# A change to a kernel

A Trainium2 kernel in raw Bass. Each change is traced through the code before it is run; then its result is given, and at the end why.

## The inputs

From the reference program:

~~~python
kernel_name = 'mk_macaron_d4_jaxref_r8_9ecdd6'
~~~

The reference program's inputs, by name, type and shape:

~~~text
L0_attn_x: float32 [4, 512, 128]
L0_attn_wq: float32 [128, 128]
L0_attn_bq: float32 [128]
L0_attn_wu: float32 [128, 128]
L0_attn_bu: float32 [128]
L0_ffn_router_w: float32 [128, 8]
L0_ffn_w0_kernel: float32 [8, 128, 688]
L0_ffn_w1_kernel: float32 [8, 128, 688]
L0_ffn_wo_kernel: float32 [8, 688, 128]
L1_attn_attention_mask: int32 [4, 512]
L1_attn_Wk: float32 [128, 128]
L1_attn_bk: float32 [128]
L1_attn_Wka: float32 [128, 128]
L1_attn_bka: float32 [128]
L1_attn_Wv: float32 [128, 128]
L1_attn_bv: float32 [128]
L1_attn_gamma: float32 [128]
L1_attn_beta: float32 [128]
L1_ffn_w1_w: float32 [512, 128]
L1_ffn_w1_s: float32 [512]
L1_ffn_w2_w: float32 [512, 128]
L1_ffn_w2_s: float32 [512]
L1_ffn_h1_w: float32 [512, 512]
L1_ffn_h1_s: float32 [512]
L1_ffn_h2_w: float32 [512, 512]
L1_ffn_h2_s: float32 [512]
L1_ffn_w3_w: float32 [128, 512]
L1_ffn_w3_s: float32 [128]
L2_attn_Wq: float32 [128, 128]
L2_attn_bq: float32 [128]
L2_attn_Wk: float32 [128, 128]
L2_attn_bk: float32 [128]
L2_attn_Wv: float32 [128, 128]
L2_attn_bv: float32 [128]
L2_attn_Wo: float32 [128, 128]
L2_attn_bo: float32 [128]
L2_ffn_Wr: float32 [128, 8]
L2_ffn_br: float32 [8]
L2_ffn_W_up: float32 [4, 128, 341]
L2_ffn_b_up: float32 [4, 341]
L2_ffn_W_down: float32 [8, 341, 128]
L2_ffn_b_down: float32 [8, 128]
L3_attn_w_q: float32 [128, 128]
L3_attn_w_k: float32 [128, 128]
L3_attn_w_v: float32 [128, 128]
L3_attn_w_o: float32 [128, 128]
L3_ffn_Wr: float32 [128, 8]
L3_ffn_br: float32 [8]
L3_ffn_W1: float32 [8, 128, 512]
L3_ffn_b1: float32 [8, 512]
L3_ffn_W2: float32 [8, 512, 256]
L3_ffn_b2: float32 [8, 256]
L3_ffn_W3: float32 [8, 256, 128]
L3_ffn_b3: float32 [8, 128]
~~~

## The kernel

This version passes the check below. Parts that the changes do not touch are left out, as marked.

~~~python
from contextlib import ExitStack
import numpy as np
import concourse.bass as bass
from concourse import mybir
ALU = mybir.AluOpType
ACT = mybir.ActivationFunctionType
F32 = mybir.dt.float32
BF16 = mybir.dt.bfloat16
F32R = mybir.dt.float32r
I32 = mybir.dt.int32
U32 = mybir.dt.uint32
X = mybir.AxisListType.X
# ... lines 13 to 62 left out
def build(nc, ins, out):
    ctx = ExitStack()
    with ctx:
        signals = []
        def signal(name):
            signals.append(Signal(ctx.enter_context(nc.semaphore(name))))
# ... lines 69 to 85 left out
        def take(name, n, dt=F32):
# ... lines 87 to 93 left out
            mem["used"].append((a, a + size))
# ... lines 95 to 309 left out
        def l0_ffn(n, pre, prepare):
# ... lines 311 to 343 left out
            tokens = iter([("turn", t) for t in range(NT)])
# ... lines 345 to 349 left out
            def pe(q):
# ... lines 351 to 403 left out
                def place(use):
# ... lines 405 to 407 left out
                    elif b[0] == "turn":
# ... lines 409 to 427 left out
                    elif use[0] == "turn":
# ... lines 429 to 471 left out
            def act(q):
# ... lines 473 to 506 left out
                def place(use):
                    if use[0] == "turn":
# ... lines 509 to 1111 left out
        def l2_ffn(n, pre, prepare):
# ... lines 1113 to 1128 left out
            order = [("up", 0, 0), ("turn", 0, 0), ("up", 0, 1), ("up", 0, 2), ("count", 0, 0), ("up", 1, 0), ("up", 1, 1), ("up", 1, 2)]
            asked = [("count", s, 0) for s in range(1, 16)] + [("back", 0, 0)]
            since = 9.0
            for i in range(16):
                for j in range(4):
                    for item, size in [(("down", i, j), 1.25)] + ([(("up", i + 2, j), 0.7)] if i + 2 < 16 and j < 3 else []):
                        if since > 2.2 and asked:
                            order.append(asked.pop(0))
                            since = 0.0
                        order.append(item)
                        since += size
                order.append(("end", i, 0))
            y_bank = lambda i, p: bank[4 + (2 * i + p) % 4]
            def pe(q):
# ... lines 1143 to 1179 left out
                for s, i, k in order:
                    if s == "count":
                        count(i)
                    elif s == "turn":
# ... lines 1184 to 1194 left out
            def act(q):
# ... lines 1196 to 1212 left out
                for s, i, k in order:
# ... lines 1214 to 1271 left out
            def pool(q):
# ... lines 1273 to 1282 left out
                for s, i, k in order:
# ... lines 1284 to 1787 left out
            rem, parts, full = split_buffers(ebuf, 0, 1792)
            qq, src = take("qq", 8192, BF16), take("ks", 8192, BF16)
            def sp(q):
                e = q.e
                e.dma_start(wq, ins["wqT0"]).then_inc(*pre_in[m % 2].land(m))
                e.dma_start(bcol, ins["L0_attn_bq"].rearrange("(p a) -> p a", a=1)).then_inc(*pre_in[m % 2].land(m))
                e.dma_start(wo, ins["wuT0"]).then_inc(*pre_in[m % 2].land(m))
                e.dma_start(bub, ins["L0_attn_bu"].partition_broadcast(128)).then_inc(*pre_in[m % 2].land(m))
            def pe(q):
                q.wait_ge(*pre_in[m % 2].at(m))
                q.wait_ge(*xt_set.at(m, 0))
                q.e.matmul(bank[7], wq, XT[m % 2][:, 0:512], start=True, stop=True).then_inc(*qk_mm.tick(m, 0))
            def act(q):
                q.wait_ge(*qk_mm.at(m, 0))
                q.e.activation(full, bank[7], ACT.Identity, bias=bcol, scale=1.0).then_inc(*qk_full.tick(m, 0))
                q.wait_ge(*qk_rem.at(m, 0))
                q.e.copy(parts[1], rem).then_inc(*qk_second.tick(m, 0))
                q.wait_ge(*qk_rest.at(m, 0))
                q.e.copy(parts[2], rem).then_inc(*qk_third.tick(m, 0))
            def dve(q):
                e = q.e
                q.wait_ge(*qk_full.at(m, 0))
                e.tensor_copy(parts[0], full).then_inc(*qk_first.tick(m, 0))
                q.wait_ge(*qk_first.now())
                e.tensor_tensor(rem, full, parts[0], ALU.subtract).then_inc(*qk_rem.tick(m, 0))
                q.wait_ge(*qk_second.at(m, 0))
                e.tensor_tensor(rem, rem, parts[1], ALU.subtract).then_inc(*qk_rest.tick(m, 0))
            def late(q):
                q.wait_ge(*qk_third.at(m, 0))
                for j in range(3):
                    q.e.dma_start(ins["scratch"][0, :, 8 * j:8 * j + 8, 0:512], parts[j]).then_inc(*scr_in[0].land(m))
            def issue(q):
                q.wait_ge(*scr_in[0].at(m))
                for j, p0, p1 in KEY_RUNS:
                    load_run(q, 0, 0, key_rows_of(src, j, p0, p1), 0, p0, p1, 0, 4, k_first.land(m, 0))
                load_run(q, 0, 0, qq[0:24, :], 0, 0, 3, 0, 4, q_first.land(m, 0))
            return Pre(sp, (wq, wk, wv, wo, bcol, bub, ebuf, qq, src), pe=pe, act=act, dve=dve, late=late, issue=issue)
        def attention(kind, n, pre, prepare):
            m = n + 1
            xT = XT[n % 2]
            wq, wk, wv, wo, bcol, bub, ebuf, qq0, src = pre.buf
            scale = 128 ** -0.5 if kind == 0 else 8 ** -0.5
            K = 96 + (3 if kind == 0 else 12)
            AHEAD = 15
            ws = [wq] if kind == 0 else [wq, wk]
            pieces = [(qq0 if kind == 0 else take("qq", 8192, BF16), take("kk", 8192, BF16)), (take("qq", 8192, BF16), take("kk", 8192, BF16))]
            rows = ins["key_rows0" if kind == 0 else "key_rows3"]
            scr = ins["scratch"]
            ebuf = take("e", 8192) if ebuf is None else ebuf
            er = [ebuf[:, i * 1024:(i + 1) * 1024] for i in range(8)]
            ve = take("ve", 16 * 16 * 16).rearrange("p (t h m) -> p t h m", t=16, h=16) if kind == 3 else None
            items = [(c, side) for side in range(len(ws)) for c in range(CHUNKS)]
            if kind == 0:
                sbuf = [split_buffers(ebuf, o, 1792) for o in range(0, 4 * 1792, 1792)]
            else:
                whole = [[ebuf[:, o:o + 1024].bitcast(BF16) for o in range(3072 * z, 3072 * z + 3072, 1024)] for z in range(2)]
                sbuf = [(ebuf[:, 6144 + i % 4 * 512:6656 + i % 4 * 512], [z[:, c * 512:(c + 1) * 512] for z in whole[side]], None)
                        for i, (c, side) in enumerate(items)]
            stores = range(len(items)) if kind == 0 else range(2)
            parts0 = [(0, 1), (1, 2), (2, 4)]
            nkb = 1 if kind == 0 else 4
            nmx = 16 * nkb
            mxa = [take("mx", nmx) for _ in range(3)]
            mneg = take("mneg", nmx)
            mpt = [take("mpt", 3 * nmx, BF16) for _ in range(3)]
            vq = [take("vq", 512) for _ in range(2)] if kind == 0 else None
            ot = [take("ot", 512) for _ in range(2)]
            rcs = [take("rc", 16) for _ in range(2)]
            osb = take("osb", NT * 128).rearrange("p (t n) -> p t n", t=NT)
            otr = [take("oT", 512) for _ in range(2)]
            oT3 = ebuf[:, 0:2048]
            nxt = prepare(m)
            first_item = 1 if kind == 0 else 0
            proj = [(s - k, k) for s in range(first_item, len(items) + 4) for k in range(5) if first_item <= s - k < len(items)]
            order = []
            def ahead(i):
                if i < 128:
                    order.append(("a", i // 8, i % 8))
                    if i % 8 == 7:
                        order.append(("split", i // 8, 0))
# ... lines 1868 to 1874 stand in the diff
                t, u = i // 8, i % 8
                if kind == 0 and t > 4 and t % 4 == 1 and u in (0, 2):
                    order.append(("add" if u == 0 else "finish", t // 4 - 1, 0))
                if i % 32 in (8, 14, 20, 26) and i // 32 + 1 < 4:
# ... lines 1879 to 1890 stand in the diff
                    order.append(("values", t + 1, 0))
            order += [("o", 15, 2), ("o", 15, 3)]
            uses_p = [("proj", i) for i, k in proj if k == 0] + ([("v", t) for t in range(NT)] if kind == 3 else [])
            uses_a, uses_m = [], []
            for s, i, u in order:
                if s == "a":
                    uses_a += [("a", i, u, 0), ("a", i, u, 1)]
                elif s == "turn":
                    uses_a += [("turn", i)]
                elif s in ("place", "values", "out"):
                    uses_m += [(s, i, u)]
                elif s == "finish" and i >= 2:
                    uses_m += [("feat", i - 2, 0)]
            place_p, before_p = turns(uses_p, 4)
            place_a, before_a = turns(uses_a, 3)
            before_m = turns(uses_m, 1)[1]
            b_bank = lambda t, u, j: bank[3 + (16 * t + 2 * u + j) % 3]
            b_before = lambda t, u, j: (16 * t + 2 * u + j - 3) // 2
            def queries(z, t, b):
                if kind == 0:
                    o = (t % 4) * 128 + b * 32
                    return z.rearrange("p (c t) -> p c t", c=16)[:, :, o:o + 32]
                o = (t % 4) * 2048 + b * 512
                return z[:, o:o + 512]
            def keys(z, t, b):
                o = ((t % 4) * 4 + b) * 512
                return z[:, o:o + 512]
            def pieces_ready(q, t):
                i = t // 4
                if kind == 0:
                    q.wait_ge(*(q_first if i == 0 else q_load[i % 2]).at(n, i))
                    q.wait_ge(*q_others.at(n))
                    q.wait_ge(*k_set.at(n, i, t % 4))
                else:
                    for first, second, load in ((q_first, q_second, q_load), (k_first, k_second, k_load)):
                        q.wait_ge(*(first if t == 0 else second if t == 1 else load[i % 2]).at(n, i))
            def claim_m(q, use):
                s, i, u = before_m[use] or ("", 0, 0)
                if s == "place":
                    q.wait_ge(*at_mrow.at(n, i, u))
                elif s == "values":
                    q.wait_ge(*at_v.at(n, i))
                elif s == "out":
                    q.wait_ge(*xsum.at(m, i))
                elif s == "feat":
                    q.wait_ge(*xt_set.at(m, i))
                return bank[7]
            def pe(q):
                e = q.e
                def project(i):
                    c, side = items[i]
                    b = before_p["proj", i]
                    if b:
                        q.wait_ge(*(qk_full if kind == 0 else qk_rem).at(n, b[1]))
                    q.wait_ge(*xt_set.at(n, c))
                    q.wait_ge(*pre_in[n % 2].at(n))
                    e.matmul(bank[place_p["proj", i]], ws[side], xT[:, c * 512:(c + 1) * 512], start=True, stop=True).then_inc(*qk_mm.tick(n, i))
                def project_v(t):
                    b = before_p["v", t]
                    q.wait_ge(*(qk_rem if b[0] == "proj" else ve_set).at(n, b[1]))
                    e.matmul(bank[place_p["v", t]][:, 0:128], xT[:, t * 128:(t + 1) * 128], wv, start=True,
                             stop=True).then_inc(*ve_mm.tick(n, t))
                def stage_a(t, u):
                    qq, kk = pieces[(t // 4) % 2]
                    b, half = u // 2, u % 2
                    pieces_ready(q, t)
                    for j in range(2):
                        p = bank[place_a["a", t, u, j]]
                        f = before_a["a", t, u, j]
                        if f:
                            q.wait_ge(*(at_max if f[0] == "a" else at_oT).at(n, *f[1:]))
                        qt = 2 * half + j
                        l, r = (keys(kk[0:72], t, b), queries(qq[0:72], t, b)) if kind == 0 else (
                            queries(qq[0:72], t, b), keys(kk[0:72], t, b))
                        e.matmul(p, l[:, qt * 128:(qt + 1) * 128], r, start=True, stop=True).then_inc(*at_a.tick(n, t, u, j))
                def put(t, b):
                    pt = mpt[t % 3].rearrange("p (b z) -> p b z", b=16)
                    p = claim_m(q, ("place", t, b))
                    q.wait_ge(*at_split.at(n, t))
                    for k in range(4):
                        a = e.matmul(p[96:K, k * 128:(k + 1) * 128], pt[:, b * 4 + k, :], identb, start=True, stop=True)
                    a.then_inc(*at_place.tick(n, t, b))
# ... lines 1973 to 2009 left out
                def turn(c, p):
# ... lines 2011 to 2028 left out
                for s, i, u in order:
                    if s == "a":
                        stage_a(i, u)
                    elif s == "place":
                        put(i, u)
                    elif s == "values":
                        values(i)
                    elif s == "b":
                        stage_b(i, u)
                    elif s == "o":
                        stage_o(i, u)
                    elif s == "turn":
                        f = before_a["turn", i]
                        q.wait_ge(*at_max.at(n, *f[1:]))
                        turn(i, bank[place_a["turn", i]])
                    elif s == "out":
                        put_out(i, claim_m(q, ("out", i, 0)), otr[i % 2])
                    elif s == "finish":
                        finish_pe(q, m, i, stage, nxt)
                q.wait_ge(*at_max.at(n, 15, 7, 1))
                q.wait_ge(*at_e.at(n, 15, 7, 1))
                if kind == 0:
                    turn(3, bank[0])
                    put_out(3, bank[1], otr[1])
                    finish_pe(q, m, 3, stage, nxt)
                else:
                    for c in range(CHUNKS):
                        turn(c, bank[c])
                    for c in range(CHUNKS):
                        q.wait_ge(*at_oT.at(n, 3))
                        put_out(c, bank[c], oT3[:, c * 512:(c + 1) * 512])
                        finish_pe(q, m, c, stage, nxt)
            def act(q):
                e = q.e
                def project(i, k):
                    rem, parts, full = sbuf[i]
                    if k == 0:
                        q.wait_ge(*qk_mm.at(n, i))
                        if kind == 0:
                            q.wait_ge(*pre_in[n % 2].at(n))
                            e.activation(full, bank[place_p["proj", i]], ACT.Identity, bias=bcol, scale=1.0).then_inc(*qk_full.tick(n, i))
                        else:
                            e.copy(parts[0], bank[place_p["proj", i]]).then_inc(*qk_high.tick(n, i))
                    elif k == 2:
                        q.wait_ge(*(run_rem if kind == 0 else qk_rem).at(n, i))
                        e.copy(parts[1], rem).then_inc(*qk_second.tick(n, i))
                    elif k == 4:
                        if kind == 0:
                            q.wait_ge(*run_rest.at(n, i))
                            e.copy(parts[2], rem).then_inc(*qk_third.tick(n, i))
                def put(t, b):
                    i_ = bank[7][96:K, :]
                    if kind == 0:
                        i_ = i_.rearrange("p (c t) -> p c t", c=16)
                    q.wait_ge(*at_place.at(n, t, b))
                    e.copy(queries(pieces[(t // 4) % 2][0][96:K], t, b), i_).then_inc(*at_mrow.tick(n, t, b))
                def values(t):
                    if t >= 2:
                        q.wait_ge(*at_av.at(n, t - 2, 1))
                    q.wait_ge(*at_vmm.at(n, t))
                    e.copy(vq[t % 2], bank[7]).then_inc(*at_v.tick(n, t))
                def stage_b(t, u):
                    if t > 0:
                        q.wait_ge(*at_av.at(n, t - 1, u // 4))
                    else:
                        for i in stores:
                            q.wait_ge(*scr_in[i].at(n))
                    for j in range(2):
                        q.wait_ge(*at_b.at(n, t, u, j))
                        e.activation(er[u][:, j * 512:(j + 1) * 512], b_bank(t, u, j), ACT.Exp, bias=0.0,
                                     scale=scale).then_inc(*at_e.tick(n, t, u, j))
                def turn(c, p):
                    if c >= 2:
                        q.wait_ge(*at_out.at(n, c - 2))
                    q.wait_ge(*at_turn.at(n, c))
                    e.copy(otr[c % 2], p).then_inc(*at_oT.tick(n, c))
                if kind == 0:
                    q.wait_ge(*scr_in[0].at(n))
                    for r in (24, 48):
                        load_run(q, 0, 0, pieces[0][0][r:r + 24, :], 0, 0, 3, 0, 4, q_others.land(n))
                for i, k in proj:
                    project(i, k)
                if kind == 3:
                    q.wait_ge(*ve_one.at(n))
                    for t in range(NT):
# ... lines 2114 to 2120 stand in the diff
                    elif s == "b":
                        stage_b(i, u)
                    elif s == "turn":
                        turn(i, bank[place_a["turn", i]])
                    elif s == "finish":
                        finish_act(q, m, i, stage, nxt)
                if kind == 0:
                    turn(3, bank[0])
                    finish_act(q, m, 3, stage, nxt)
                else:
                    for c in range(CHUNKS):
                        q.wait_ge(*at_turn.at(n, c))
                        e.copy(oT3.rearrange("p (b u t) -> p u b t", b=4, u=16)[:, 4 * c:4 * c + 4, :, :],
                               bank[c].rearrange("p (u b t) -> p u b t", u=4, b=4)).then_inc(*at_oT.tick(n, c))
                    for c in range(CHUNKS):
                        finish_act(q, m, c, stage, nxt)
            def dve(q):
                e = q.e
                def project(i, k):
                    rem, parts, full = sbuf[i]
                    if k == 1:
                        if i >= 4:
                            q.wait_ge(*run_third.at(n, i - 4))
                        q.wait_ge(*qk_high.at(n, i))
                        e.tensor_tensor(rem, bank[place_p["proj", i]], parts[0], ALU.subtract).then_inc(*qk_rem.tick(n, i))
                    elif k == 3:
                        q.wait_ge(*qk_second.at(n, i))
                        e.tensor_tensor(rem, rem, parts[1], ALU.subtract).then_inc(*qk_rest.tick(n, i))
                def order_keys(i, lo, hi, key):
                    q.wait_ge(*(k_first.at(n, 0) if i == 0 else k_src.at(n, i)))
                    if i >= 2:
                        q.wait_ge(*at_b.at(n, 4 * i - 5, 7, 1))
                    e.tensor_copy(pieces[i % 2][1][0:72, :].rearrange("p (g c t) -> p g c t", g=16, c=16)[:, 4 * lo:4 * hi, :, :],
                                  src[0:72, :].rearrange("p (c g t) -> p g c t", g=16, c=16)[:, 4 * lo:4 * hi, :, :]).then_inc(*k_set.tick(n, i, key))
                def stage_a(t, u):
                    b, half = u // 2, u % 2
                    if t >= 3:
                        q.wait_ge(*at_split.at(n, t - 3))
                    for j in range(2):
                        o = (b * 4 + 2 * half + j) * nkb
                        q.wait_ge(*at_a.at(n, t, u, j))
                        e.tensor_reduce(mxa[t % 3][:, o:o + nkb], bank[place_a["a", t, u, j]].rearrange("p (k n) -> p k n", k=nkb), X,
                                        ALU.max).then_inc(*at_max.tick(n, t, u, j))
                def split(t):
                    pt = mpt[t % 3].rearrange("p (b z) -> p b z", b=16)
                    p0, p1, p2 = (pt[:, :, i * nkb:(i + 1) * nkb] for i in range(3))
                    v = lambda z: z.rearrange("p (b k) -> p b k", k=nkb)
                    q.wait_ge(*at_max.now())
                    if t >= 3:
                        q.wait_ge(*at_place.at(n, t - 3, 3))
                    e.tensor_scalar(p0, v(mxa[t % 3]), -1.0, None, ALU.mult).then_inc(*step.tick())
                    q.wait_ge(*step.now())
                    e.scalar_tensor_tensor(v(mneg), v(mxa[t % 3]), -1.0, p0, ALU.mult, ALU.subtract).then_inc(*step.tick())
                    q.wait_ge(*step.now())
                    e.tensor_copy(p1, v(mneg)).then_inc(*step.tick())
                    q.wait_ge(*step.now())
                    e.tensor_tensor(p2, v(mneg), p1, ALU.subtract).then_inc(*at_split.tick(n, t))
                def close(t):
                    o = ot[t % 2]
                    if t >= 2:
                        q.wait_ge(*at_norm.at(n, t - 2))
                    q.wait_ge(*at_av.at(n, t, 1))
                    e.transpose(o, bank[6]).then_inc(*at_o.tick(n, t))
                    q.wait_ge(*at_o.now())
                    e.reciprocal(rcs[t % 2], o.rearrange("p (c m) -> p c m", m=32)[:, :, 8]).then_inc(*at_rc.tick(n, t))
                def add(c, p):
                    xc = x[:, 4 * c:4 * c + 4, :]
                    if kind == 0:
                        q.wait_ge(*at_bias.at(n, c))
                    q.wait_ge(*at_out.at(n, c))
                    e.tensor_tensor(xc, xc, p.rearrange("p (t n) -> p t n", t=4), ALU.add).then_inc(*xsum.tick(m, c))
                if kind == 3:
                    for i, k in proj:
                        project(i, k)
                else:
                    for j in range(4):
                        order_keys(0, j, j + 1, j)
                for s, i, u in order:
                    if s == "keys" and kind == 0:
                        order_keys(i, u, u + 1, u)
# ... lines 2201 to 2208 left out
                    elif s == "finish":
# ... lines 2210 to 2217 left out
            def pool(q):
# ... lines 2219 to 2248 left out
                for s, i, u in order:
                    if s == "o" and u == 3:
                        close(i)
                    elif s == "turn":
                        add_bias(i)
                    elif s == "finish":
# ... lines 2255 to 2261 left out
            def sp(q):
# ... lines 2263 to 2310 left out
                for s, i, u in order:
# ... lines 2312 to 2317 left out
                    elif s == "finish":
# ... lines 2319 to 2346 left out
        for n in range(LAST):
            mem["used"] = list(held[n])
            s, nxt = made[n][1](n, nxt, prepare)
            stages.append((s, nxt))
# ... lines 2351 to 2505 left out
~~~

## The check

Each version is built for the chip and then run in the instruction-level simulator with its race detector on. The run must end, and the outputs must be finite and agree with the reference within bounds. A version can fail by a data race, a semaphore race, a deadlock, NaN or inf, wrong values, a read of memory that it has not written, or a refusal by the build. The simulator fills memory that was never written with NaN and refuses most reads of bytes that still belong to an earlier tile. The race detector takes semaphore waits and drains, with what follows from them, as order. Queue order serves between TensorE's matmuls and transposes, except in the row-tile case below; on another engine it does not order a compute instruction's write after an earlier compute instruction's read, whatever the distance. It also counts as data races, when nothing orders them, two engines on one PSUM bank and 32-partition quadrant, reads included; two matmuls from different row tiles of one tiling mode into one bank and quadrant; and two Pool instructions in which different Q7 cores both read or both write the same 16 partitions, the cores being counted from each operand's start partition. A wait on an engine's compute instruction covers its earlier compute instructions. Most reads of SBUF or PSUM bytes last written under another tensor's name are refused, padding included.

## Change 1, to the kernel above

~~~diff
--- before.py
+++ after.py
@@ -1868,7 +1868,7 @@
             for i in range(AHEAD):
                 ahead(i)
                 if 8 <= i < 12:
-                    order.append(("place", 0, i - 8))
+                    order += [("place", 0, i - 8), ("put", 0, i - 8)]
             if kind == 0:
                 order.append(("values", 0, 0))
             for i in range(128):
@@ -1879,12 +1879,17 @@
                     order.append(("keys", i // 32 + 1, (i % 32 - 8) // 6))
                 order.append(("b", t, u))
                 ahead(i + AHEAD)
-                if u % 2 == 1 and t + 1 < 16:
-                    order.append(("place", t + 1, u // 2))
-                if u in (1, 3) and t > 0:
-                    order.append(("o", t - 1, 2 + u // 2))
-                if u in (5, 7):
-                    order.append(("o", t, u // 2 - 2))
+                if u in (3, 7):
+                    if t + 1 < 16:
+                        order.append(("place", t + 1, u // 2 - 1))
+                        order.append(("put", t + 1, u // 2 - 1))
+                    if u == 7 or t > 0:
+                        for k in range(2):
+                            order.append(("o", t, k) if u == 7 else ("o", t - 1, 2 + k))
+                    if t + 1 < 16:
+                        order.append(("place", t + 1, u // 2))
+                if u in (0, 4) and (u == 4 or t > 0) and t + u // 4 < 16:
+                    order.append(("put", t + u // 4, 3 - u // 2))
                 if kind == 0 and t >= 4 and t % 4 == 0 and u in (5, 7):
                     order.append(("turn" if u == 5 else "out", t // 4 - 1, 0))
                 if u == 6 and t + 1 < 16 and kind == 0:
@@ -2114,7 +2119,7 @@
                         q.wait_ge(*ve_mm.at(n, t))
                         e.copy(ve[:, t, :, 0:8], bank[place_p["v", t]][:, 0:128].rearrange("p (h d) -> p h d", h=16)).then_inc(*ve_set.tick(n, t))
                 for s, i, u in order:
-                    if s == "place":
+                    if s == "put":
                         put(i, u)
                     elif s == "values":
                         values(i)
~~~

### Trace

Step 1. The hunks in order.
- Hunk 1, warm-up loop: for i = 8..11, `("put", 0, i - 8)` now follows `("place", 0, i - 8)` in `order`. It touches tile 0, bank[7], `at_place` and `at_mrow`.
- Hunk 2, main loop: the one `place` per odd u, and the `o` entries at u = 1, 3, 5, 7, become groups at u = 3 and u = 7. Separate `put` entries are added, some of them deferred to u = 4 and to u = 0 of the next tile. It touches bank[7] claims, `at_place`, `at_mrow`, `at_av` and the `o` stages.
- Hunk 3, act loop: the evacuation `put(i, u)` runs on `"put"` instead of `"place"`. No buffer, shape or tag changes.

Step 2. Hunk 1 by hand. `order` is a Python list that each engine walks in sequence. In the warm-up, i = 8 gives a(1,0), place(0,0), put(0,0); i = 9 gives a(1,1), place(0,1), put(0,1); i = 11 ends with place(0,3), put(0,3). PE ignores `"put"` since its printed chain has no such branch. Act ignores `"place"`. PE's place(0,1) claims bank[7] and waits `at_mrow.at(n, 0, 0)`, which act raises at put(0,0) with no other act entry between. After that, values(0) claims bank[7] against place(0,3), and act's put(0,3) stands ahead of act's values(0). This is the same act sequence as before, so the warm-up is sound.

Step 3. Hunk 2, first trip: is every (tile, b) placed and put exactly once?
- t = 0, u = 3: place(1,0), put(1,0), then no `o` because t = 0 and u is 3, then place(1,1).
- t = 0, u = 4: `("put", t + u // 4, 3 - u // 2)` = put(1,1).
- t = 0, u = 7: place(1,2), put(1,2), o(0,0), o(0,1), place(1,3).
- t = 1, u = 0: put(1,3).
- t = 0, u = 0: excluded by `(u == 4 or t > 0)`, and tile 0 was put in warm-up.
- Last: t = 14, u = 7 places (15,3); t = 15, u = 0 puts it. At t = 15, u = 4 the index is 16, which `< 16` rejects.
The count is complete, with each put after its place. The order of puts on act stays 0, 1, 2, 3 per tile, so the `at_mrow` sequence is unchanged.

Step 4. The `o` entries: could act's exp wait on an `at_av` that PE issues later? Act's b(t,0..3) waits `at_av.at(n, t - 1, 0)`. o(t-1,0) and o(t-1,1) both stand after b(t-1,7) and before b(t,0). Act's b(t,4..7) waits `at_av.at(n, t - 1, 1)`, and o(t-1,2), o(t-1,3) stand after b(t,3) and before b(t,4). The last tile's o(15,0), o(15,1) come at u = 7 and the appended o(15,2), o(15,3) follow. Where exactly `at_av` is raised inside `stage_o` is left out; the entry order gives no cycle here.

Step 5. bank[7] claims with the deferred put. `uses_m` takes `place`, `values`, `out` (and late `finish`) in `order` sequence, and `turns(uses_m, 1)` has a single slot, so by its use each claim has its immediate predecessor. (The body of `turns` is left out; one bank admits no other predecessor that keeps it safe.)
- place(t+1,1) at u = 3 waits mrow(t+1,0). Act's put(t+1,0) follows act's b(t,3), whose matmuls PE already issued. It closes.
- values(t+1) at u = 6 waits mrow(t+1,1). Act's put(t+1,1) is at u = 4, after b(t,4), and PE passes b(t,4), b(t,5), b(t,6) before values. It closes.
- place(t+1,2) at u = 7 waits on values(t+1), that is `at_v`, which act raises at u = 6. It closes.
- place(t+1,3) waits mrow(t+1,2), put immediately before the `o` pair. It closes.

Step 6. What claims bank[7] between place(t+1,3) and its put at the next u = 0? For most tiles the next claim is place(t+2,0) at u = 3 of tile t+1, long after put(t+1,3). The other claimant is `out`: `if kind == 0 and t >= 4 and t % 4 == 0 and u in (5, 7): order.append(("turn" if u == 5 else "out", t // 4 - 1, 0))`. It stands after the changed block in the same trip. For t = 4, u = 7 the list reads:
b(4,7), a(6,6), place(5,2), put(5,2), o(4,0), o(4,1), place(5,3), out(0); then i = 40: b(5,0), a(6,7), split(6), put(5,3).
So the immediate predecessor of out(0) in `uses_m` is place(5,3).

Step 7. Follow PE. It issues place(5,3), then runs `put_out(i, claim_m(q, ("out", i, 0)), otr[i % 2])`. `claim_m` finds s == "place" and executes `q.wait_ge(*at_mrow.at(n, i, u))` for (5,3). PE has not yet issued b(5,0), since that is the next entry.

Step 8. Follow act. After put(5,2) its next printed action is stage_b(5,0): `q.wait_ge(*at_av.at(n, t - 1, u // 4))`, then `q.wait_ge(*at_b.at(n, t, u, j))` for (5,0,0). Only PE's b(5,0) raises that. put(5,3), whose `e.copy(...).then_inc(*at_mrow.tick(n, t, b))` would release PE, is the entry after. `"out"` has no branch on act that could evacuate early.
PE waits for mrow(5,3); act waits for b(5,0); each release is behind the other's wait. Could another engine raise either signal? `at_mrow.tick` is printed only in act's `put`, and the `at_b` tick belongs to PE's stage_b (its lines are left out). Nothing breaks the cycle. In the earlier order, act evacuated place(5,3) at the same list position, ahead of b(5,0), so the same claim was met.

Step 9. Does something fail before tile 4? PE's stage_b is left out, so which `at_mrow` it awaits is not visible. If b(t,0) awaited mrow(t,3), the hang would come at tile 1, which is the same class. If it awaits only its own block, tiles 1 to 4 run. In the `order` walk bank[7] is written only after a claim and read by act only after `at_place`, so no new bank conflict shows. The row writes `queries(pieces[...][96:K], t, b)` go to the same columns as before, one exp later, and no new operand or allocation appears.

Step 10. Hunk 3: act's `"place"` branch is gone, and its wait `at_place.at(n, t, b)` moves with `put`. No wait is lost.

Step 11. Weighing. The cycle at t = 4, u = 7 with kind 0 is certain on every schedule, because both queues are in program order and both waits are unconditional. No earlier race, bad read or illegal operand was found. The forecast is that layer 0's attention stops, with PE at out(0) and act at the exp of b(5,0).

Verdict before the run: it deadlocks (chance of passing: 3 in 100).

### Result

The version deadlocked.

~~~text
DeadlockException: Deadlock detected!
simulate(): machine quiescent with 56 timeline(s) still parked — deadlock:
  core 0 I-14283: parked on SemWait { wait: SyncWait { sync_type: semaphore, id: 241, ant_name: Some("at_mrow"), wait_mode: sem_ge_imm, wait_value: Some(24), wait_reg: None }, receive_overhead_ns: 29 }
  core 0 I-2308: parked on SemWait { wait: SyncWait { sync_type: semaphore, id: 113, ant_name: Some("var"), wait_mode: sem_ge_imm, wait_value: Some(9), wait_reg: None }, receive_overhead_ns: 35 }
[cut]
~~~

## Trying a fix

Steps 6 to 8 found it. `at_mrow` awaited at 24 is likely 4 * 5 + 3 + 1, the put(5,3) that out(0) claims; the `var` line is another wait and the rest is cut. The put must precede `out`; elsewhere it may stay deferred.

~~~diff
--- before.py
+++ after.py
@@ -1889,6 +1889,9 @@
                     if t + 1 < 16:
                         order.append(("place", t + 1, u // 2))
-                if u in (0, 4) and (u == 4 or t > 0) and t + u // 4 < 16:
+                early = kind == 0 and t > 4 and t % 4 == 1 and u == 0
+                if u in (0, 4) and (u == 4 or t > 0) and t + u // 4 < 16 and not early:
                     order.append(("put", t + u // 4, 3 - u // 2))
+                if kind == 0 and t >= 4 and t % 4 == 0 and u == 7:
+                    order.append(("put", t + 1, 3))
                 if kind == 0 and t >= 4 and t % 4 == 0 and u in (5, 7):
                     order.append(("turn" if u == 5 else "out", t // 4 - 1, 0))
~~~

In the trips t = 4, 8 and 12 act now evacuates places (5,3), (9,3) and (13,3) before `out`, and `early` drops exactly those three deferred puts, so each is still put once. PE has issued each place by then, so act is released. Every other claim keeps its put ahead of it, including feat at t = 13. The risk left is a later wait in `stage_o` or `finish_pe`, whose lines are left out. Chance of passing: 86 in 100.

The patched version passed the check.

The run confirms the cure: with three puts moved ahead of `out`, the check passed; the patched version was not run on a chip. It gives up the deferral of block 3 for tiles 5, 9 and 13 and keeps the rest of the change. The risk it named in `stage_o` and `finish_pe` rested on left-out lines, and no fault showed there. The hunk was tested on top of change 1, in one run. The try's sentence "Every other claim keeps its put ahead of it, including feat at t = 13" is false as worded. The use just before feat(0) is out(2), so that claim awaits `xsum` for chunk 2, whose `add` stands earlier at t = 13, u = 0. With kind 0, place(t+1,2) likewise awaits `at_v` of values(t+1), not a put.

## Why change 1 failed

The rule is the code's own: in-order queues with crossed waits. Before the change act evacuated on `"place"`, ahead of b(5,0), which protected the claim. A chip would hang too, since the Trainium skill's page on debugging hangs names unsatisfiable semaphore waits as a cause; not run on a chip.

The trace in hindsight. The forecast of the trace was right. Steps 6 to 8 decided it.

Step 6, "then i = 40: b(5,0)": false. keys and add come first, since t = 5, u = 0 appends `"add"` for chunk 0 and i % 32 = 8 appends keys(2,0). Step 7, "that is the next entry", is false for the same reason; b(5,0) is only PE's next action, as neither name has a printed PE branch. Step 8, "is the entry after", is false in the same way: a(6,7) and split(6) stand between b(5,0) and put(5,3), which is only act's next action.

Step 9, "one exp later": false for blocks 0 and 2, which moved from u = 1 and 5 to u = 3 and 7, two later. Blocks 1 and 3 are one later. Its "read by act only after `at_place`" is also false: act's `values` reads bank[7] after `at_vmm`.

Step 9's doubt about an earlier hang at tile 1 rested on left-out stage_b lines; the pass of the patched version, which still defers put(1,3) behind b(1,0), settles it. Step 5 leaned on the unseen body of `turns`. Its "place(t+1,2) at u = 7 waits on values(t+1)" holds for kind 0 only: with kind 3 no `values` entry is listed, and the claim awaits mrow(t+1,1), whose put stands at u = 4, so it closes there too.

To carry over. When a buffer's release is moved later in a shared order list than its fill, check every other claimant of that buffer listed between the two, including rare conditional ones, for a wait that blocks the work the release now stands behind.
